# A change to a kernel

A Trainium2 kernel in raw Bass. Each change is traced through the code before it is run; then its result is given, and at the end why.

## The inputs

From the reference program:

~~~python
kernel_name = 'mk_prb_d1_jaxref_r8_047af4'
~~~

The reference program's inputs, by name, type and shape:

~~~text
L0_attn_x: float32 [2, 1024, 128]
L0_attn_qkv_w: float32 [384, 128]
L0_attn_qkv_b: float32 [384]
L0_attn_out_w: float32 [128, 128]
L0_attn_out_b: float32 [128]
L0_ffn_ew: float32 [6, 3]
L0_ffn_act_w: float32 [6]
L0_ffn_We: float32 [20, 128, 128]
L0_ffn_be: float32 [20, 128]
L0_ffn_Wq: float32 [6, 128, 128]
L0_ffn_Wk: float32 [6, 128, 128]
L0_ffn_Wv: float32 [6, 128, 128]
L0_ffn_Wo: float32 [6, 128, 128]
L0_ffn_ln_g: float32 [128]
L0_ffn_ln_b: float32 [128]
~~~

## The kernel

This version passes the check below. Parts that the changes do not touch are left out, as marked.

~~~python
import concourse.bass as bass
from concourse import mybir
from contextlib import ExitStack
F32 = mybir.dt.float32
BF16 = mybir.dt.bfloat16
ACT = mybir.ActivationFunctionType
ALU = mybir.AluOpType
AX = mybir.AxisListType
D = 128
NB, S = 2, 1024
T = NB * S
TT = T // 128
TB = S // 128
CH = 512
NCH = S // CH
HA, DA = 16, 8
HB, DB = 8, 16
NODES, PREV = 6, 5
UP = 8
RING = 4
STAGES = 4
KROW = 96
MROW = KROW
KALL = KROW + 3
STRIP = 32
GQ = 256
VW = 32
LROW = 16
SCALE_A, SCALE_B = DA ** -0.5, DB ** -0.5
EPS_A, EPS_B = 1e-5, 1e-6
MASKED = -1e30
Q_ROWS = [(0, 3, 1), (3, 6, 2), (4, 5, 1)]
K_ROWS = [(2, 5, 1), (1, 6, 4), (0, 1, 1)]
def edges():
    first, out = 0, []
    for c in range(NODES):
        n = min(c + 1, PREV)
        out.append(((first + n - 1, first, first + n // 2), (c, c - n + 1, c - n + 1 + n // 2)))
        first += n
    return out
KEY_TILES = {"A": [[0], [1, 7], [2, 6], [3, 5], [4]], "B": [[j] for j in range(TB)]}
N_TILES = {kind: len(KEY_TILES[kind]) for kind in "AB"}
N_PROBS = {"A": 5, "B": 4}
MT_SLOT = {"A": 1, "B": 3}
def key_tiles(kind, i):
    out, at = [], 0
    for j in KEY_TILES[kind][i]:
        q0 = 128 * j if kind == "A" else 0
        out.append((j, at, q0))
        at += S - q0
    return out
def query_tiles(kind, i):
    if kind == "B":
        return [(i, 0, S)]
    return [(TB - 1 - j, at, at + S - q0) for j, at, q0 in key_tiles(kind, i)]
def width(kind, i):
    return query_tiles(kind, i)[-1][2]
def pieces(kind, i):
    return [(lo, min(lo + CH, width(kind, i))) for lo in range(0, width(kind, i), CH)]
def strip_blocks(kind, g):
    return [g, TB - 1 - g] if kind == "A" else [2 * g, 2 * g + 1]
def block_column(kind, t):
    g = next(g for g in range(S // GQ) if t in strip_blocks(kind, g))
    return g * GQ + strip_blocks(kind, g).index(t) * 128
def last_tile(kind, g):
    return [j for tiles in KEY_TILES[kind] for j in tiles if kind == "B" or j <= max(strip_blocks(kind, g))][-1]
N_PIECES = {k: sum(len(pieces(k, j)) for j in range(N_TILES[k])) for k in "AB"}
NODE_AT = {(4, 4): ("node", 0), (4, 6): ("node", 1)}
PREP_AT = {(1, 1): ("k", 0), (1, 5): ("k", 1), (5, 1): ("q", 0), (5, 5): ("q", 1),
           (6, 1): ("v", 0), (6, 5): ("v", 1)}
PREP_A_AT = {(2, 2): ("k", 0), (3, 2): ("k", 1), (4, 2): ("q", 0), (5, 2): ("q", 1),
             (6, 2): ("v", 0), (6, 4): ("v", 1)}
XA_AT = {(1, 1): ("xa", 0), (1, 5): ("xa", 1), (2, 1): ("xa", 2), (2, 5): ("xa", 3)}
FIN_AT = {(4, 4): ("lnode", 0), (4, 6): ("lnode", 1), (5, 1): ("fin", 0), (5, 5): ("fin", 1)}
TAIL_AT = {(0, 2): ("direct", 0), (0, 4): ("skip", 0), (0, 6): ("skip", 1), (1, 2): ("direct", 1),
           (1, 4): ("contexts", 0), (1, 5): ("contexts", 1), (1, 6): ("turned", 0), (1, 7): ("turned", 1)}
N_LATE = 3
WO = D + 1
START_AT = {(0, 0): ("bias", 1), (0, 1): ("bias", 2), (0, 2): ("bias", 3),
            (0, 4): ("rot", 8), (1, 2): ("rot", 9), (1, 4): ("rot", 10), (2, 2): ("rot", 11),
            (2, 4): ("rot", 12), (3, 2): ("rot", 13), (3, 4): ("rot", 14), (4, 2): ("rot", 15),
            (4, 4): ("va", 2), (5, 2): ("va", 3)}
KINDS = ["A0", "AL", "AZ", "B0", "BL", "BE", "T"]
TIMES = {"A0": 1, "AL": NB * HA // UP - 2, "AZ": 1, "B0": 1, "BL": (NODES - 1) * NB, "BE": 1, "T": 1}
EXTRA = {"A0": START_AT, "AL": {}, "AZ": PREP_A_AT, "B0": PREP_AT, "BL": {**NODE_AT, **PREP_AT},
         "BE": {**XA_AT, **FIN_AT}, "T": {}}
PREPARES = ("AZ", "B0", "BL")
CUT_AT = {**{k: {} for k in ("A0", "AL", "BE", "T")}, "AZ": {3: [0], 4: [1], 5: [2], 6: [3]},
          "B0": {1: [0], 2: [1], 5: [2], 6: [3]}, "BL": {1: [0], 2: [1], 5: [2], 6: [3]}}
READ_AT = {"B0": {2: [0], 3: [1]}, "BL": {2: [0]}, "BE": {2: [0]}}
SPREAD_AT = {"B0": 4, "BL": 3, "BE": 3, "T": 0}
NORM_AT = {"B0": 7, "BL": 4, "BE": 4}
STEPS = {k: 3 if k == "T" else UP for k in KINDS}
TURNS = {k: N_TILES["A"] if k[0] == "A" else TB for k in KINDS}
def step_at(kind, which, turn):
    if which is None:
        return None
    turns = [0, 2, 3, 5, 6] if which == "A" and kind[0] != "A" else list(range(N_TILES[which]))
    return turns.index(turn) if turn in turns else None
def which_turns(kind):
    return "A" if kind[0] == "A" else "B"
def kind_at(kind, k, lag):
    if k - lag >= 0:
        return None if kind == "T" else kind[0]
    return {"A0": None, "AL": "A", "AZ": "A", "B0": "A", "BL": "B", "BE": "B", "T": "B"}[kind]
class Count:
    def __init__(self, **per):
        self.per = {k: per.get(k, 0) for k in KINDS}
    def before(self, kind, r):
        n = sum(self.per[x] * TIMES[x] for x in KINDS[:KINDS.index(kind)])
        return n + r * self.per[kind] if TIMES[kind] > 1 and self.per[kind] else n
    def after(self, kind, r):
        return self.before(kind, r) + self.per[kind]
def pieces_before(kind, k):
    return sum(N_PIECES[kind_at(kind, u, 2)] for u in range(k) if kind_at(kind, u, 2))
def steps_before(kind, k, lag):
    return sum(N_TILES[kind_at(kind, u, lag)] for u in range(k) if kind_at(kind, u, lag))
PHASES = Count(A0=1, AL=1, AZ=1, B0=1, BL=1, BE=1)
PIECES = Count(**{k: pieces_before(k, STEPS[k]) for k in KINDS})
MAXIMA = Count(**{k: steps_before(k, UP, 0) for k in KINDS if k != "T"})
ADDED = Count(**{k: steps_before(k, STEPS[k], 2) for k in KINDS})
PREPS = Count(AZ=1, B0=1, BL=1)
PREP_STEPS = Count(**{k: len(EXTRA[k]) for k in ("AZ", "B0", "BL")})
NODE_PHASES = Count(BL=1)
NORMS = Count(B0=NB, BL=1, BE=1, T=1)
CUR_COPIES = Count(BL=4)
CUR_FIRST = 2
FINISH = [(0, TB), (TB, TB // 2), (TB + TB // 2, TB // 2)]
N_CONST = 12 + 2 * RING
def added(kind, r, k):
    if k < -3:
        return ADDED.before(kind, r) - (N_TILES[kind_at(kind, 0, 3)] if kind_at(kind, 0, 3) else 0)
    return ADDED.before(kind, r) + steps_before(kind, k + 3, 2)
def piece_no(kind, k, j):
    which = kind_at(kind, k, 2)
    return pieces_before(kind, k) + sum(len(pieces(which, t)) for t in range(j))
def prep_no(kind, what, w):
    return [v for _, v in sorted(EXTRA[kind].items())].index((what, w)) + 1
def dual_attention_kernel(nc, x, w_qk, w_va, w_oa, b_a, out_b, cos, sin, ew, act_w, we_t, we_q,
                          be, wq, wk, wv, wo, ln_g, ln_b, out):
    ctx = ExitStack()
    with ctx:
        def sb(name, shape, dt=F32):
            return ctx.enter_context(nc.sbuf_tensor(name, shape, dt))
        def pb(name, shape, dt=F32):
            return ctx.enter_context(nc.psum_tensor(name, shape, dt))
        def sem(name):
            return ctx.enter_context(nc.semaphore(name))
        qk_dram = {"A": nc.dram_tensor("dram_qk_a", (2, 6, NB * HA * DA, S), BF16).ap(),
                   "B": nc.dram_tensor("dram_qk_b", (2, 6, NB * HB * DB, S), BF16).ap()}
        raw_dram = {"A": nc.dram_tensor("dram_raw_a", (NB * HA, 128, GQ), F32).ap(),
                    "B": nc.dram_tensor("dram_raw_b", (NB * HB, 128, GQ), F32).ap()}
        rec_dram = {"A": nc.dram_tensor("dram_rec_a", (NB, HA, S), F32).ap(),
                    "B": nc.dram_tensor("dram_rec_b", (NB, HB, S), F32).ap()}
# ... lines 155 to 188 left out
        ewb = sb("ewb", [128, NODES * 3])
        actb = sb("actb", [128, NODES])
        be_sb = sb("be_sb", [128, NODES * 3])
        vbias = sb("vbias", [128, NODES * 3])
        row_o = sb("row_o", [1, 128])
        rec_h = sb("rec_h", [128, TB])
        lng = sb("lng", [128, D])
        lnb = sb("lnb", [128, D])
        stats = sb("stats", [128, TT * 6])
        mv = sb("mv", [128, TT * 2])
        rstd = sb("rstd", [128, TT])
        power = sb("power", [128, TT])
        zeros = sb("zeros", [128, CH])
        fin = sb("fin", [128, T])
# ... lines 203 to 210 left out
        cps = pb("cps", [128, CH])
        misc = pb("misc", [128, CH])
        sems = ("wqk_in wa_in wb_in dve_const pool_const ln_stats ln_pow xn_ready xt_ps xt_sb dve_order rot_ps rot_done "
                "rope_full rope_hi rope_res rope_mid a_low va_ps va_sb comp_ps comp_sb wo_ready bias_ps bias_used x_ready "
                "cur_ready s1_ready max_done max_parts "
                "mt_ready mrow_sb s2_ready exp_done pv_done ctx_sb vs_ready prep_ps prep_full parts_done v_ready "
                "node_ready vsrc_in sums_in ctx_in rec_ready rec_out rec_in ctx_ready last_ctx lnode_ps lnode_sb spread_zero spread_in dir_ps dir_used base_ps base_sb base_t xa_ps xa_done fin_ps fin_sb "
                "fin_stats fin_pow out_ready stored")
        (wqk_in, wa_in, wb_in, dve_const, pool_const, ln_stats, ln_pow, xn_ready, xt_ps, xt_sb, dve_order, rot_ps, rot_done,
         rope_full, rope_hi, rope_res, rope_mid, a_low, va_ps, va_sb, comp_ps, comp_sb, wo_ready, bias_ps,
         bias_used, x_ready, cur_ready, s1_ready, max_done,
         max_parts, mt_ready, mrow_sb, s2_ready, exp_done, pv_done, ctx_sb, vs_ready, prep_ps, prep_full,
         parts_done, v_ready, node_ready, vsrc_in, sums_in, ctx_in, rec_ready, rec_out, rec_in, ctx_ready, last_ctx, lnode_ps, lnode_sb, spread_zero, spread_in,
         dir_ps, dir_used, base_ps, base_sb, base_t, xa_ps,
         xa_done, fin_ps, fin_sb, fin_stats, fin_pow, out_ready, stored) = [sem(n) for n in sems.split()]
        x_in = [sem(f"x_in{n}") for n in range(NB)]
        qk_in = [sem(f"qk_in{n}") for n in range(RING)]
        mrow_in = [sem(f"mrow_in{n}") for n in range(RING)]
        ctx_out = [sem(f"ctx_out{n}") for n in range(2)]
        written = sem("written")
        a_written = [sem(f"a_written{n}") for n in range(STAGES)]
# ... lines 232 to 237 left out
        misc_rows = misc[0:3 * TB, 0:64].bitcast(BF16)
        def need(eng, s, value):
            if isinstance(value, int) and value <= 0:
                return
            eng.wait_ge(s, value)
        def walk(phase):
            phase("A0", 0, 0, 0)
            for r in range(TIMES["AL"]):
                phase("AL", r, 0, 0)
            phase("AZ", 0, 0, 0)
            phase("B0", 0, 0, 1)
            for c in range(1, NODES):
                for b in range(NB):
                    phase("BL", (c - 1) * NB + b, c, b)
            phase("BE", 0, 0, 0)
            phase("T", 0, 0, 1)
        def head_row(kind, r, k, b):
            if kind[0] == "A" or kind == "B0" and k < 0:
                return {"A0": 0, "AL": r * UP + UP, "AZ": 3 * UP, "B0": 4 * UP}[kind] + k
            here = {"B0": 0, "BL": b * -1 + 1, "BE": 1, "T": 0}[kind]
            other = {"B0": 1, "BL": b, "BE": 0, "T": 1}[kind]
            return here * HB + k if 0 <= k < UP else other * HB + k % UP
        block = ctx.enter_context(nc.Block())
        @block.sync
        def _(sp):
            xt = x.rearrange("(t p) d -> p t d", p=128)
            def load_x(h):
                sp.dma_start(xtok[:, h * S:(h + 1) * S].rearrange("p (t d) -> p t d", d=D),
                             xt[:, h * TB:(h + 1) * TB, :]).then_inc(x_in[h], 16)
# ... lines 267 to 286 left out
            def write_parts(which, n, rows, op, w, done, parts_ready, only=(0, 1, 2)):
                for part in only:
                    lo, hi, step = (Q_ROWS, K_ROWS)[op][part]
                    groups = len(range(lo, hi, step))
                    sp.wait_ge(*parts_ready[part])
                    sp.dma_start(qk_dram[which][op, lo:hi:step, rows, w * CH:(w + 1) * CH
                                                ].rearrange("r p s -> p r s"),
                                 parts[n % STAGES][:, part:part + 1, :].broadcast_to([128, groups, CH])
                                 ).then_inc(done, 16)
            def write_a(n, only=(0, 1, 2)):
                b, w, op = n // (2 * NCH), n // 2 % NCH, n % 2
                write_parts("A", n, slice(b * 128, (b + 1) * 128), op, w, a_written[n % STAGES],
                            [(rope_hi, n + 1), (rope_mid, n + 1), (a_low, n + 1)], only)
# ... lines 300 to 307 left out
            def load_unit(kind, r, k, b):
                which = "B" if kind[0] == "B" or (kind, k) == ("AZ", UP) else "A"
                row = 0 if (kind, k) == ("AZ", UP) else head_row(kind, r, k, b)
                dims, slot = (DA, DB)[which == "B"], k % RING
                if k < UP:
                    need(sp, pv_done, added(kind, r, k - RING))
                else:
                    need(sp, written, 4 * 3 * 16 * PREPS.after(kind, r))
                for op, dst in ((0, qs[slot]), (1, ks[slot])):
                    sp.dma_start(dst[0:6 * dims, :],
                                 qk_dram[which][op, :, bass.ds(row * dims, dims), :]
                                 ).then_inc(qk_in[slot], 16)
# ... lines 320 to 322 left out
            def store(n):
                t0, tiles = FINISH[n]
                sp.wait_ge(out_ready, n + 1)
                sp.dma_start(out.rearrange("(t p) d -> p t d", p=128)[:, t0:t0 + tiles, :],
                             fin[:, t0 * D:(t0 + tiles) * D].rearrange("p (t d) -> p t d", d=D)).then_inc(stored, 16)
            def norm_batches(kind, b):
                return {"B0": [0, 1], "BL": [b], "BE": [0], "T": [1]}.get(kind, [])
            def normed(kind):
                which, heads, width = ("A", HA, DA) if kind == "B0" else ("B", HB, DB)
                return which, heads, heads - N_LATE * (kind == "T"), width
            def read_before(kind, r, b, which_of, what):
                which, heads, some, width = normed(kind)
                cols = heads * S // 128
                for n in which_of:
                    batch = norm_batches(kind, b)[n]
                    raw = raw_dram[which][bass.ds(batch * heads, some), :, :]
                    if what == "sums":
                        sp.dma_start(sums[0:some * S // cols, n * cols:(n + 1) * cols],
                                     raw[:, LROW:128:VW, :].rearrange("h g (a n) -> h g a n", n=cols)
                                     ).then_inc(sums_in, 16)
                        continue
                    dst = ctx_a[:, n * S:(n + 1) * S] if which == "A" else ctx_b
                    for g in range(S // GQ):
                        sp.dma_start(dst[0:some * width, g * GQ:(g + 1) * GQ], raw[:, g * VW:g * VW + width, :]
                                     ).then_inc(ctx_in, 16)
            def spread_reciprocals(kind, r, b):
                which, heads, some, width = normed(kind)
                cols = heads * S // 128
                sp.wait_ge(rec_ready, NORMS.after(kind, r))
                for n, batch in enumerate(norm_batches(kind, b)):
                    sp.dma_start(rec_dram[which][bass.ds(batch, 1), 0:some, :].rearrange("o h (a n) -> (o h a) n", n=cols),
                                 sums[0:some * S // cols, n * cols:(n + 1) * cols]).then_inc(rec_out, 16)
            def read_reciprocals(kind, r, b):
                which, heads, some, width = normed(kind)
                sp.wait_ge(rec_out, 16 * NORMS.after(kind, r))
                for n, batch in enumerate(norm_batches(kind, b)):
                    dst = table[:, n * S:(n + 1) * S] if which == "A" else rec_b[0:some * width, :]
                    src = rec_dram[which][bass.ds(batch, 1), 0:some, :].rearrange("o h n -> (o h) n")
                    sp.dma_start(dst, src.unsqueeze(1).broadcast_to([some, width, S])).then_inc(rec_in, 16)
            def phase(kind, r, c, b):
                ph = PHASES.before(kind, r)
                for k in range(STEPS[kind]):
# ... lines 365 to 377 left out
                        for s in ctx_out if k == min(READ_AT[kind]) else ():
                            sp.wait_ge(s, 16 * (UP // 2) * ph)
                        sp.wait_ge(prep_ps, PREP_STEPS.before(kind, r))
                        read_before(kind, r, b, READ_AT[kind][k], "sums")
                    if kind == "T" and k == SPREAD_AT[kind]:
                        spread_reciprocals(kind, r, b)
                    if k == UP - 1 and kind not in ("A0", "BE", "T"):
                        load_unit(kind, r, UP, b)
                    if kind_at(kind, k, 1):
                        sp.wait_ge(mrow_sb, u)
                        sp.dma_start(qs[(k - 1) % RING][MROW:KALL, :].rearrange("a (i n) -> a i n", n=128),
                                     mrows[(k - 1) % 2][:, :]).then_inc(mrow_in[(k - 1) % RING], 16)
                    if k == SPREAD_AT.get(kind):
# ... lines 391 to 393 left out
                    if kind == "BE" and UP - N_LATE <= k:
                        n = k - (UP - N_LATE)
                        sp.wait_ge(spread_zero, 1)
                        for g in range(4):
                            sp.dma_start(late_wo[g * VW:g * VW + DB, n, g, 0:D], last_wo[k * DB:(k + 1) * DB, :]
                                         ).then_inc(spread_in, 16)
                    if kind == "BE" and k == UP - 1:
                        for n in range(2):
                            sp.wait_ge(ctx_out[n], 16 * ((UP // 2) * (ph + 1) - 1 - n))
                        sp.wait_ge(lnode_ps, NCH)
                        read_before("T", 0, 1, [0], "sums")
                        read_before("T", 0, 1, [0], "contexts")
                    if kind == "A0" and 3 <= k < 3 + 2 * NCH:
                        write_a(2 * NCH + k - 3)
                    if kind == "A0" and k == UP - 1:
                        for s in a_written:
                            sp.wait_ge(s, 2 * 3 * 16)
                    if kind in PREPARES and k == 5:
                        need(sp, node_ready, 2 * NODE_PHASES.after(kind, r))
                        need(sp, prep_ps, PREP_STEPS.before(kind, r))
                        sp.dma_start(vsrc[:, :], srcT[:, bass.ds((c + 1) // 2 * T + b * S, S)]
                                     ).then_inc(vsrc_in, 16)
                    for n in CUT_AT[kind].get(k, []):
                        g = 4 * PREPS.before(kind, r) + n
                        write_parts("B", n, bass.ds(b * 128, 128), 1 - n // 2, n % 2, written,
                                    [(parts_done, 4 * g + 1), (parts_done, 4 * g + 3), (parts_done, 4 * g + 4)])
                    if k == UP - 1 and kind == "A0":
                        load_unit(kind, r, UP, b)
            walk(phase)
            for n in range(1, len(FINISH)):
                store(n)
            sp.wait_ge(stored, 16 * len(FINISH))
            for n in range(2):
                sp.wait_ge(ctx_out[n], 16 * (UP // 2 * (NB * HA // UP + NODES * NB) - 1 - n))
            sp.wait_ge(written, 4 * 3 * 16 * NODES * NB)
            sp.wait_ge(rec_out, 16 * NORMS.after("T", 0))
        @block.gpsimd
        def _(pool):
# ... lines 432 to 463 left out
            def low_part(n):
                pool.wait_ge(rope_mid, n + 1)
                pl.tensor_tensor(parts[n % STAGES][:, 2, :], full[n % STAGES][:, :], parts[n % STAGES][:, 1, :],
                                 ALU.subtract).then_inc(a_low, 1)
            def deviations(n):
                t0, tiles = FINISH[n]
                pool.wait_ge(fin_stats, n + 1)
                pl.tensor_tensor(rstd[:, t0:t0 + tiles], rstd[:, t0:t0 + tiles], power[:, t0:t0 + tiles], ALU.pow
                                 ).then_inc(fin_pow, 1)
            def rest(n):
                pool.wait_ge(rope_hi, n + 1)
                pl.tensor_tensor(full[n % STAGES][:, :], full[n % STAGES][:, :], parts[n % STAGES][:, 0, :],
                                 ALU.subtract).then_inc(rope_res, 1)
# ... lines 477 to 482 left out
            def phase(kind, r, c, b):
                ph = PHASES.before(kind, r)
                for k in range(STEPS[kind]):
                    u = UP * ph + k
                    if kind_at(kind, k, 1):
# ... lines 488 to 491 left out
                        pool.wait_ge(max_parts, 4 * v + 1)
                        pl.tensor_tensor(mres[:, :], nm[:, :], mp[:, 0:TB], ALU.subtract).then_inc(max_parts, 1)
                        pool.wait_ge(max_parts, 4 * v + 2)
                        pl.tensor_tensor(mp[:, TB:2 * TB], mres[:, :], zeros[:, 0:TB], ALU.add).then_inc(max_parts, 1)
                        pool.wait_ge(max_parts, 4 * v + 3)
                        pl.tensor_tensor(mp[:, 2 * TB:3 * TB], mres[:, :], mp[:, TB:2 * TB],
                                         ALU.subtract).then_inc(max_parts, 1)
                    if kind != "T":
                        which = kind[0]
# ... lines 501 to 504 left out
                        if kind in ("A0", "AL") and k == 0:
                            pool.wait_ge(va_sb, TT // 4 if kind == "AL" else TB // 4)
                        if which == "B":
                            pool.wait_ge(v_ready, NCH * PREPS.before(kind, r))
                        src = (vtok_a, vtok_b)[which == "B"][:, :].rearrange("p (t d) -> p t d", d=D)
                        pl.tensor_copy(vs[k % RING][:, :, 0:dims],
                                       src[:, bass.ds(batch * TB, TB), bass.ds(head * dims, dims)]
                                       ).then_inc(vs_ready, 1)
                    if kind == "A0" and k == 0:
                        pool.wait_ge(bias_used, 4)
                        xt3 = xtok[:, :].rearrange("p (t d) -> p t d", d=D)
                        pl.tensor_tensor(xt3, xt3, lnb[:, :].unsqueeze(1).broadcast_to([128, TT, D]), ALU.add
                                         ).then_inc(x_ready, 1)
                    if kind == "A0" and 2 <= k < 2 + 2 * NCH:
                        n = 2 * NCH + k - 2
# ... lines 520 to 566 left out
        def _(act):
            def transposed(g):
                act.wait_ge(xt_ps, g + 1)
                nc.scalar.copy(srcT[:, g * CH:(g + 1) * CH], half[g]).then_inc(xt_sb, 1)
            def high_part(n):
                act.wait_ge(rope_full, n + 1)
                need(act, a_written[n % STAGES], 3 * 16 * (n // STAGES))
                nc.scalar.copy(parts[n % STAGES][:, 0, :], full[n % STAGES][:, :]).then_inc(rope_hi, 1)
            def middle_part(n):
                act.wait_ge(rope_res, n + 1)
                nc.scalar.copy(parts[n % STAGES][:, 1, :], full[n % STAGES][:, :]).then_inc(rope_mid, 1)
            def values_a(g):
                act.wait_ge(va_ps, g + 1)
                nc.scalar.copy(vtok_a[:, g * CH:(g + 1) * CH], half[2 + g]).then_inc(va_sb, 1)
            def products(n):
                for w in range(3):
                    act.wait_ge(comp_ps, n + 1)
                    nc.scalar.activation(comp[:, (5 * n + w) * D:(5 * n + w + 1) * D],
                                         half[n % 4][:, w * D:(w + 1) * D], ACT.Copy,
                                         scale=ewb[:, 3 * n + w:3 * n + w + 1]).then_inc(comp_sb, 1)
# ... lines 587 to 601 left out
            def phase(kind, r, c, b):
                ph = PHASES.before(kind, r)
                for k in range(STEPS[kind]):
                    u = UP * ph + k
                    for i in range(TURNS[kind]):
                        if i == MT_SLOT[which_turns(kind)] + 1 and kind_at(kind, k, 1):
                            act.wait_ge(mt_ready, u)
                            need(act, mrow_in[(k - 3) % RING], 16 * (2 * ph + (k - 3) // RING + 1)
                                 if kind_at(kind, k, 3) else 0)
# ... lines 611 to 613 left out
                        if j is not None:
# ... lines 615 to 618 left out
                            for n, (lo, hi) in enumerate(pieces(which, j)):
                                bank = (piece_no(kind, k, j) + n) % 2
                                act.wait_ge(s2_ready, x0 + n + 1)
                                nc.scalar.activation(buf[:, lo:hi], s2[bank][:, 0:hi - lo], ACT.Exp,
                                                     scale=scale).then_inc(exp_done, 1)
                        if i == 0 and kind_at(kind, k, 3):
                            act.wait_ge(pv_done, added(kind, r, k - 3))
                            if (kind, k) == ("T", 2):
                                act.wait_ge(dir_ps, 1)
                            else:
                                need(act, ctx_out[(k - 3) % 2], 16 * ((UP // 2) * ph + (k - 3) // 2))
                            nc.scalar.copy(csb[(k - 3) % 2][:, :], cps[:, 0:GQ]).then_inc(ctx_sb, 1)
                        if kind == "A0" and 2 <= k < 2 + 2 * NCH and i == 1:
                            high_part(2 * NCH + k - 2)
                        if kind == "A0" and 2 <= k < 2 + 2 * NCH and i == 3:
# ... lines 634 to 637 left out
            def extra(kind, r, c, b, ph, what, w):
                if what == "va":
                    act.wait_ge(va_ps, w + 1)
                    nc.scalar.copy(vtok_a[:, w * CH:(w + 1) * CH], misc[:, :]).then_inc(va_sb, 1)
                elif what == "fin":
                    act.wait_ge(fin_ps, w + 1)
                    nc.scalar.copy(fin[:, w * CH:(w + 1) * CH], misc[:, :]).then_inc(fin_sb, 1)
            walk(phase)
        @block.vector
        def _(dve):
            ve = nc.vector
            order = [0]
            def after(ins):
                order[0] += 1
                ins.then_inc(dve_order, 1)
                dve.wait_ge(dve_order, order[0])
            def moments(src, t0, tiles):
                for t in range(t0, t0 + tiles):
                    last = ve.bn_stats(stats[:, 6 * t:6 * t + 6], src[:, t * D:(t + 1) * D])
                after(last)
                for t in range(t0, t0 + tiles):
                    last = ve.bn_aggr(mv[:, 2 * t:2 * t + 2], stats[:, 6 * t:6 * t + 6])
                after(last)
# ... lines 661 to 702 left out
            def biases(w):
                dve.wait_ge(bias_ps, w + 1)
                if w == 0:
                    ve.tensor_tensor(vbias[:, :], misc[:, 0:3 * NODES], ewb[:, :], ALU.mult).then_inc(bias_used, 1)
                    dve.wait_ge(bias_used, 1)
                    after(ve.tensor_copy(bias_b[:, :], vbias[:, :]))
# ... lines 709 to 718 left out
            def last_moments(n):
                t0, tiles = FINISH[n]
                if n == 0:
                    dve.wait_ge(fin_sb, NCH)
                moments(fin, t0, tiles)
                ve.tensor_scalar_add(rstd[:, t0:t0 + tiles], mv[:, 2 * t0 + 1:2 * (t0 + tiles):2], EPS_B
                                     ).then_inc(fin_stats, 1)
            def finish(n):
                t0, tiles = FINISH[n]
                dve.wait_ge(fin_pow, n + 1)
                for t in range(t0, t0 + tiles):
                    last = ve.tensor_scalar(fin[:, t * D:(t + 1) * D], fin[:, t * D:(t + 1) * D], mv[:, 2 * t:2 * t + 1],
                                            rstd[:, t:t + 1], ALU.subtract, ALU.mult)
                after(last)
                cols = slice(t0 * D, (t0 + tiles) * D)
                f3 = fin[:, cols].rearrange("p (t d) -> p t d", d=D)
                after(ve.tensor_tensor(f3, f3, lng[:, :].unsqueeze(1).broadcast_to([128, tiles, D]), ALU.mult))
                ve.tensor_tensor(fin[:, cols], fin[:, cols], xtok[:, cols], ALU.add).then_inc(out_ready, 1)
            def take_projection(kind, r, c, b, ph, what, w):
                dve.wait_ge(prep_ps, PREP_STEPS.before(kind, r) + prep_no(kind, what, w))
                if what == "v":
                    need(dve, vs_ready, UP * ph)
                    ve.tensor_copy(vtok_b[:, bass.ds(b * TB * D + w * CH, CH)], misc[:, :]).then_inc(v_ready, 1)
                    return
                dve.wait_ge(cur_ready, CUR_FIRST + CUR_COPIES.after(kind, r))
                if what == "node":
                    ve.tensor_scalar(srcT[:, bass.ds(c * T + b * S + w * CH, CH)], misc[:, :], cur_bias[:, 2:3], None,
                                     ALU.add).then_inc(node_ready, 1)
                    return
                need(dve, written, 4 * 3 * 16 * PREPS.before(kind, r))
# ... lines 749 to 751 left out
            def phase(kind, r, c, b):
# ... lines 753 to 755 left out
                for k in range(STEPS[kind]):
                    u = UP * ph + k
                    for i in range(TURNS[kind]):
# ... lines 759 to 789 left out
                        if what == "xa":
                            dve.wait_ge(x_ready, 1)
                            dve.wait_ge(xa_ps, g + 1)
                            ve.tensor_tensor(xtok[:, g * CH:(g + 1) * CH], misc[:, :], xtok[:, g * CH:(g + 1) * CH],
                                             ALU.add).then_inc(xa_done, 1)
            walk(phase)
            def late_head(n, t0, tiles):
                for t in range(t0, t0 + tiles):
                    at = t % 3 * WO
                    if t % 3 == 0 or t == t0:
                        some = min(3 - t % 3, t0 + tiles - t)
                        after(ve.reciprocal(rec_h[:, t:t + some],
                                            late[t // 3][:, at + D:at + D + (some - 1) * WO + 1:WO]))
                    dst = fin[:, S + t * D:S + (t + 1) * D]
                    if n == 0:
                        last = ve.tensor_scalar(dst, late[t // 3][:, at:at + D], rec_h[:, t:t + 1], None, ALU.mult)
                    else:
                        last = ve.scalar_tensor_tensor(dst, late[t // 3][:, at:at + D], rec_h[:, t:t + 1], dst,
                                                       ALU.mult, ALU.add)
                return last
            def take_late(n):
                dve.wait_ge(dir_ps, n + 1)
                last = late_head(n, 0, TB)
                last.then_inc(dir_used, 1)
                dve.wait_ge(dir_used, n + 1)
            dve.wait_ge(sums_in, 16 * NORMS.after("T", 0))
            cols, rows = HB * S // 128, (HB - N_LATE) * 128 // HB
            ve.reciprocal(sums[0:rows, 0:cols], sums[0:rows, 0:cols]).then_inc(rec_ready, 1)
            last_moments(0)
            take_late(0)
            finish(0)
            rows = slice(0, (HB - N_LATE) * DB)
            dve.wait_ge(rec_in, 16 * NORMS.after("T", 0))
            dve.wait_ge(ctx_in, 16 * (S // GQ) * NORMS.after("T", 0))
            for w in range(NCH):
                cols = slice(w * CH, (w + 1) * CH)
                ve.tensor_tensor(ctx_b[rows, cols], ctx_b[rows, cols], rec_b[rows, cols], ALU.mult
                                 ).then_inc(last_ctx, 1)
            take_late(1)
            for w in range(NCH):
                dve.wait_ge(base_ps, w + 1)
                dve.wait_ge(fin_ps, NCH)
                ve.tensor_scalar(full[w][:, :], base[w], bias_b[:, 3 * NODES - 1:3 * NODES], None, ALU.add
                                 ).then_inc(base_sb, 1)
            for w in range(NCH):
                dve.wait_ge(base_t, w + 1)
                tok = slice(S + w * CH, S + (w + 1) * CH)
                after(ve.tensor_tensor(fin[:, tok], base[w], fin[:, tok], ALU.add))
            dve.wait_ge(dir_ps, N_LATE)
            for n in range(1, len(FINISH)):
                after(late_head(N_LATE - 1, FINISH[n][0] - TB, FINISH[n][1]))
                last_moments(n)
            for n in range(1, len(FINISH)):
                finish(n)
        @block.tensor
        def _(pe):
            te = nc.tensor
            def mm(dst, lhsT, rhs, start=True, stop=True):
                return te.matmul(dst, lhsT, rhs, start=start, stop=stop)
            def mm_strips(dst, lhsT, rhs, start=True, stop=True):
                for c0 in range(0, 128, STRIP):
                    last = te.matmul(dst[c0:c0 + STRIP, :], lhsT[:, c0:c0 + STRIP], rhs, start=start, stop=stop,
                                     tile_position=(0, c0))
                return last
            pe.wait_ge(pool_const, 4)
            def transposes(batch):
                for t in range(batch * TB, (batch + 1) * TB):
                    pe.wait_ge(xn_ready, t + 1)
                    last = te.transpose(half[t // 4][:, t % 4 * 128:(t % 4 + 1) * 128], xn[:, t * D:(t + 1) * D],
                                        ident[:, :])
                    if t % 4 == 3:
                        last.then_inc(xt_ps, 1)
            def rotate(m, bank):
                chunk, w = m // 4, m % 4
                mm(bank[:, :], w_a[:, w * D:(w + 1) * D], srcT[:, chunk * CH:(chunk + 1) * CH]).then_inc(rot_ps, 1)
            def values_a(g, bank):
                for t in range(4):
                    last = mm(bank[:, t * D:(t + 1) * D], srcT[:, (4 * g + t) * D:(4 * g + t + 1) * D],
                              w_a[:, 4 * D:5 * D])
                last.then_inc(va_ps, 1)
            def products(n):
                need(pe, va_sb, min(n - 1, 2))
                need(pe, comp_sb, 3 * (n - 3))
                for w in range(3):
                    last = mm(half[n % 4][:, w * D:(w + 1) * D], we_t_sb[:, (3 * n + w) * D:(3 * n + w + 1) * D],
                              w4_sb[:, (w * NODES + n) * D:(w * NODES + n + 1) * D])
                last.then_inc(comp_ps, 1)
# ... lines 877 to 947 left out
            def bank_free(kind, r, k, i, extra):
                uses = [(u, MT_SLOT[which_turns(kind)], 0, "mt", u) for u in range(STEPS[kind]) if kind_at(kind, u, 1)]
                uses = sorted(uses + [(*at, 1, *v) for at, v in EXTRA[kind].items()])
                n = [x[:3] for x in uses].index((k, i, int(extra)))
                if n:
                    need(pe, *release(kind, r, *uses[n - 1][3:]))
                else:
                    need(pe, mrow_sb, UP * PHASES.before(kind, r) - 1)
            def extra(kind, r, c, b, what, w):
# ... lines 957 to 983 left out
                elif what == "xa":
                    pe.wait_ge(ctx_ready, NB)
                    for t in range(4):
                        at = 4 * w // TB * S + block_column("A", (4 * w + t) % TB)
                        last = mm_strips(misc[:, t * D:(t + 1) * D], ctx_a[:, at:at + 128], w_a[:, 5 * D:6 * D])
                    last.then_inc(xa_ps, 1)
                elif what == "lnode":
                    pe.wait_ge(ctx_ready, NORMS.after(kind, r))
                    mm_strips(misc[:, :], last_wo, ctx_b[:, cols], stop=False)
                    mm_strips(misc[:, :], last_we, srcT[:, (NODES - 1) * T + w * CH:(NODES - 1) * T + (w + 1) * CH],
                              start=False).then_inc(lnode_ps, 1)
                else:
                    pe.wait_ge(lnode_sb, w + 1)
                    turned(misc, full[w]).then_inc(fin_ps, 1)
            def turned(bank, src):
                for t in range(4):
                    last = te.transpose(bank[:, t * D:(t + 1) * D], src[:, t * D:(t + 1) * D], ident[:, :])
                return last
            def late_head(n):
                pe.wait_ge(ctx_sb, UP * PHASES.before("T", 0) - N_LATE + n + 1)
                pe.wait_ge(spread_in, 16 * 4 * N_LATE)
                pe.wait_ge(spread_zero, 1 + N_LATE)
                pe.wait_ge(max_done, MAXIMA.before("T", 0))
                need(pe, dir_used, n)
                for t in range(TB):
                    at = t % 3 * WO
                    last = mm(late[t // 3][:, at:at + WO], csb[(UP - N_LATE + n) % 2][:, t % 2 * 128:(t % 2 + 1) * 128],
                              late_wo[:, n, t // 2, :])
                last.then_inc(dir_ps, 1)
            def tail(what, w):
                cols = slice(w * CH, (w + 1) * CH)
                src = (NODES - 1) * T + S + w * CH
                rows = (HB - N_LATE) * DB
                if what == "direct":
                    late_head(w)
                elif what == "skip":
                    pe.wait_ge(mrow_sb, UP * PHASES.before("T", 0))
                    mm_strips(base[w], last_we, srcT[:, src:src + CH], stop=False)
                elif what == "contexts":
                    pe.wait_ge(last_ctx, w + 1)
                    mm_strips(base[w], last_wo[0:rows, :], ctx_b[0:rows, cols], start=False).then_inc(base_ps, 1)
                else:
                    pe.wait_ge(base_sb, w + 1)
                    turned(base[w], full[w]).then_inc(base_t, 1)
            def score_piece(kind, r, k, j, n):
                which = kind_at(kind, k, 2)
# ... lines 1030 to 1083 left out
                        if (k, i) in EXTRA[kind]:
                            bank_free(kind, r, k, i, True)
                            extra(kind, r, c, b, *EXTRA[kind][k, i])
                        if kind == "T" and (k, i) in TAIL_AT:
                            tail(*TAIL_AT[k, i])
            walk(phase)
            late_head(N_LATE - 1)
def rotation_tables():
    import numpy as np
    half = DA // 2
    inv = (1.0 / np.float32(10000.0) ** (np.arange(half, dtype=np.float32) / np.float32(half))).astype(np.float32)
    angles = np.outer(np.arange(S, dtype=np.float32), inv).astype(np.float32)
    cos, sin = np.cos(angles).T, np.sin(angles).T
    cos = np.tile(np.concatenate([cos, cos]), (HA, 1))
    sin = np.tile(np.concatenate([-sin, sin]), (HA, 1))
    return np.ascontiguousarray(cos, dtype=np.float32), np.ascontiguousarray(sin, dtype=np.float32)
def kernel(**inputs):
# ... lines 1101 to 1105 left out
    w, bias = a["attn_qkv_w"], a["attn_qkv_b"]
# ... lines 1107 to 1126 left out
    args = [nc.dram_tensor(f"in_{k}", v.shape, mybir.dt.from_np(v.dtype), kind="ExternalInput").ap()
            for k, v in arrays.items()]
    out = nc.dram_tensor("out", (T, D), F32, kind="ExternalOutput").ap()
# ... lines 1130 to 1133 left out
~~~

## The check

Each version is built for the chip and then run in the instruction-level simulator with its race detector on. The run must end, and the outputs must be finite and agree with the reference within bounds. A version can fail by a data race, a semaphore race, a deadlock, NaN or inf, wrong values, a read of memory that it has not written, or a refusal by the build. The simulator fills memory that was never written with NaN and refuses most reads of bytes that still belong to an earlier tile.

## Change 1, to the kernel above

~~~diff
--- before.py
+++ after.py
@@ -72,8 +72,9 @@
              (6, 2): ("v", 0), (6, 4): ("v", 1)}
 XA_AT = {(1, 1): ("xa", 0), (1, 5): ("xa", 1), (2, 1): ("xa", 2), (2, 5): ("xa", 3)}
 FIN_AT = {(4, 4): ("lnode", 0), (4, 6): ("lnode", 1), (5, 1): ("fin", 0), (5, 5): ("fin", 1)}
-TAIL_AT = {(0, 2): ("direct", 0), (0, 4): ("skip", 0), (0, 6): ("skip", 1), (1, 2): ("direct", 1),
-           (1, 4): ("contexts", 0), (1, 5): ("contexts", 1), (1, 6): ("turned", 0), (1, 7): ("turned", 1)}
+TAIL_AT = {(0, 1): ("direct", 0), (0, 2): ("direct", 1), (0, 4): ("skip", 0), (0, 6): ("skip", 1),
+           (1, 1): ("direct", 2), (1, 2): ("direct", 3), (1, 4): ("contexts", 0), (1, 6): ("contexts", 1)}
+LATE_TILES = [(0, 6), (6, 2)]
 N_LATE = 3
 WO = D + 1
 START_AT = {(0, 0): ("bias", 1), (0, 1): ("bias", 2), (0, 2): ("bias", 3),
@@ -125,7 +126,7 @@
 NORMS = Count(B0=NB, BL=1, BE=1, T=1)
 CUR_COPIES = Count(BL=4)
 CUR_FIRST = 2
-FINISH = [(0, TB), (TB, TB // 2), (TB + TB // 2, TB // 2)]
+FINISH = [(0, TB)] + [(TB + t0, tiles) for t0, tiles in LATE_TILES]
 N_CONST = 12 + 2 * RING
 def added(kind, r, k):
     if k < -3:
@@ -192,6 +193,7 @@
         vbias = sb("vbias", [128, NODES * 3])
         row_o = sb("row_o", [1, 128])
         rec_h = sb("rec_h", [128, TB])
+        shift = sb("shift", [128, TB])
         lng = sb("lng", [128, D])
         lnb = sb("lnb", [128, D])
         stats = sb("stats", [128, TT * 6])
@@ -214,14 +216,14 @@
                 "rope_full rope_hi rope_res rope_mid a_low va_ps va_sb comp_ps comp_sb wo_ready bias_ps bias_used x_ready "
                 "cur_ready s1_ready max_done max_parts "
                 "mt_ready mrow_sb s2_ready exp_done pv_done ctx_sb vs_ready prep_ps prep_full parts_done v_ready "
-                "node_ready vsrc_in sums_in ctx_in rec_ready rec_out rec_in ctx_ready last_ctx lnode_ps lnode_sb spread_zero spread_in dir_ps dir_used base_ps base_sb base_t xa_ps xa_done fin_ps fin_sb "
+                "node_ready vsrc_in sums_in ctx_in rec_ready rec_out rec_in ctx_ready last_ctx lnode_ps lnode_sb spread_zero spread_in dir_ps dir_used shift_ready fin_hat base_ps base_sb base_t xa_ps xa_done fin_ps fin_sb "
                 "fin_stats fin_pow out_ready stored")
         (wqk_in, wa_in, wb_in, dve_const, pool_const, ln_stats, ln_pow, xn_ready, xt_ps, xt_sb, dve_order, rot_ps, rot_done,
          rope_full, rope_hi, rope_res, rope_mid, a_low, va_ps, va_sb, comp_ps, comp_sb, wo_ready, bias_ps,
          bias_used, x_ready, cur_ready, s1_ready, max_done,
          max_parts, mt_ready, mrow_sb, s2_ready, exp_done, pv_done, ctx_sb, vs_ready, prep_ps, prep_full,
          parts_done, v_ready, node_ready, vsrc_in, sums_in, ctx_in, rec_ready, rec_out, rec_in, ctx_ready, last_ctx, lnode_ps, lnode_sb, spread_zero, spread_in,
-         dir_ps, dir_used, base_ps, base_sb, base_t, xa_ps,
+         dir_ps, dir_used, shift_ready, fin_hat, base_ps, base_sb, base_t, xa_ps,
          xa_done, fin_ps, fin_sb, fin_stats, fin_pow, out_ready, stored) = [sem(n) for n in sems.split()]
         x_in = [sem(f"x_in{n}") for n in range(NB)]
         qk_in = [sem(f"qk_in{n}") for n in range(RING)]
@@ -381,7 +383,10 @@
                         read_before(kind, r, b, READ_AT[kind][k], "sums")
                     if kind == "T" and k == SPREAD_AT[kind]:
                         spread_reciprocals(kind, r, b)
-                    if k == UP - 1 and kind not in ("A0", "BE", "T"):
+                    if (kind, r, k) == ("AL", 0, UP - 1):
+                        for s in a_written:
+                            sp.wait_ge(s, 2 * 3 * 16)
+                    if k == UP - 1 and kind not in ("BE", "T"):
                         load_unit(kind, r, UP, b)
                     if kind_at(kind, k, 1):
                         sp.wait_ge(mrow_sb, u)
@@ -405,9 +410,6 @@
                         read_before("T", 0, 1, [0], "contexts")
                     if kind == "A0" and 3 <= k < 3 + 2 * NCH:
                         write_a(2 * NCH + k - 3)
-                    if kind == "A0" and k == UP - 1:
-                        for s in a_written:
-                            sp.wait_ge(s, 2 * 3 * 16)
                     if kind in PREPARES and k == 5:
                         need(sp, node_ready, 2 * NODE_PHASES.after(kind, r))
                         need(sp, prep_ps, PREP_STEPS.before(kind, r))
@@ -417,8 +419,6 @@
                         g = 4 * PREPS.before(kind, r) + n
                         write_parts("B", n, bass.ds(b * 128, 128), 1 - n // 2, n % 2, written,
                                     [(parts_done, 4 * g + 1), (parts_done, 4 * g + 3), (parts_done, 4 * g + 4)])
-                    if k == UP - 1 and kind == "A0":
-                        load_unit(kind, r, UP, b)
             walk(phase)
             for n in range(1, len(FINISH)):
                 store(n)
@@ -510,7 +510,7 @@
                         pl.tensor_copy(vs[k % RING][:, :, 0:dims],
                                        src[:, bass.ds(batch * TB, TB), bass.ds(head * dims, dims)]
                                        ).then_inc(vs_ready, 1)
-                    if kind == "A0" and k == 0:
+                    if kind == "A0" and k == 6:
                         pool.wait_ge(bias_used, 4)
                         xt3 = xtok[:, :].rearrange("p (t d) -> p t d", d=D)
                         pl.tensor_tensor(xt3, xt3, lnb[:, :].unsqueeze(1).broadcast_to([128, TT, D]), ALU.add
@@ -624,7 +624,7 @@
                         if i == 0 and kind_at(kind, k, 3):
                             act.wait_ge(pv_done, added(kind, r, k - 3))
                             if (kind, k) == ("T", 2):
-                                act.wait_ge(dir_ps, 1)
+                                act.wait_ge(dir_ps, len(LATE_TILES))
                             else:
                                 need(act, ctx_out[(k - 3) % 2], 16 * ((UP // 2) * ph + (k - 3) // 2))
                             nc.scalar.copy(csb[(k - 3) % 2][:, :], cps[:, 0:GQ]).then_inc(ctx_sb, 1)
@@ -643,6 +643,13 @@
                     act.wait_ge(fin_ps, w + 1)
                     nc.scalar.copy(fin[:, w * CH:(w + 1) * CH], misc[:, :]).then_inc(fin_sb, 1)
             walk(phase)
+            for n in range(1, len(FINISH)):
+                t0, tiles = FINISH[n]
+                act.wait_ge(shift_ready, n)
+                for t in range(t0, t0 + tiles):
+                    last = nc.scalar.activation(fin[:, t * D:(t + 1) * D], fin[:, t * D:(t + 1) * D], ACT.Identity,
+                                                bias=shift[:, t - TB:t - TB + 1], scale=rstd[:, t:t + 1])
+                last.then_inc(fin_hat, 1)
         @block.vector
         def _(dve):
             ve = nc.vector
@@ -725,11 +732,12 @@
                                      ).then_inc(fin_stats, 1)
             def finish(n):
                 t0, tiles = FINISH[n]
-                dve.wait_ge(fin_pow, n + 1)
-                for t in range(t0, t0 + tiles):
-                    last = ve.tensor_scalar(fin[:, t * D:(t + 1) * D], fin[:, t * D:(t + 1) * D], mv[:, 2 * t:2 * t + 1],
-                                            rstd[:, t:t + 1], ALU.subtract, ALU.mult)
-                after(last)
+                if n == 0:
+                    dve.wait_ge(fin_pow, 1)
+                    for t in range(t0, t0 + tiles):
+                        last = ve.tensor_scalar(fin[:, t * D:(t + 1) * D], fin[:, t * D:(t + 1) * D],
+                                                mv[:, 2 * t:2 * t + 1], rstd[:, t:t + 1], ALU.subtract, ALU.mult)
+                    after(last)
                 cols = slice(t0 * D, (t0 + tiles) * D)
                 f3 = fin[:, cols].rearrange("p (t d) -> p t d", d=D)
                 after(ve.tensor_tensor(f3, f3, lng[:, :].unsqueeze(1).broadcast_to([128, tiles, D]), ALU.mult))
@@ -808,10 +816,10 @@
                                                        ALU.mult, ALU.add)
                 return last
             def take_late(n):
-                dve.wait_ge(dir_ps, n + 1)
-                last = late_head(n, 0, TB)
-                last.then_inc(dir_used, 1)
-                dve.wait_ge(dir_used, n + 1)
+                for p, (t0, tiles) in enumerate(LATE_TILES):
+                    dve.wait_ge(dir_ps, 2 * n + p + 1)
+                    late_head(n, t0, tiles).then_inc(dir_used, 1)
+                    dve.wait_ge(dir_used, 2 * n + p + 1)
             dve.wait_ge(sums_in, 16 * NORMS.after("T", 0))
             cols, rows = HB * S // 128, (HB - N_LATE) * 128 // HB
             ve.reciprocal(sums[0:rows, 0:cols], sums[0:rows, 0:cols]).then_inc(rec_ready, 1)
@@ -835,11 +843,17 @@
                 dve.wait_ge(base_t, w + 1)
                 tok = slice(S + w * CH, S + (w + 1) * CH)
                 after(ve.tensor_tensor(fin[:, tok], base[w], fin[:, tok], ALU.add))
-            dve.wait_ge(dir_ps, N_LATE)
             for n in range(1, len(FINISH)):
-                after(late_head(N_LATE - 1, FINISH[n][0] - TB, FINISH[n][1]))
+                dve.wait_ge(dir_ps, 2 * (N_LATE - 1) + n)
+                after(late_head(N_LATE - 1, *LATE_TILES[n - 1]))
                 last_moments(n)
             for n in range(1, len(FINISH)):
+                t0, tiles = FINISH[n]
+                dve.wait_ge(fin_pow, n + 1)
+                ve.scalar_tensor_tensor(shift[:, t0 - TB:t0 - TB + tiles], mv[:, 2 * t0:2 * (t0 + tiles):2], -1.0,
+                                        rstd[:, t0:t0 + tiles], ALU.mult, ALU.mult).then_inc(shift_ready, 1)
+            for n in range(1, len(FINISH)):
+                dve.wait_ge(fin_hat, n)
                 finish(n)
         @block.tensor
         def _(pe):
@@ -999,13 +1013,14 @@
                 for t in range(4):
                     last = te.transpose(bank[:, t * D:(t + 1) * D], src[:, t * D:(t + 1) * D], ident[:, :])
                 return last
-            def late_head(n):
+            def late_head(m):
+                n, (t0, tiles) = m // 2, LATE_TILES[m % 2]
                 pe.wait_ge(ctx_sb, UP * PHASES.before("T", 0) - N_LATE + n + 1)
                 pe.wait_ge(spread_in, 16 * 4 * N_LATE)
                 pe.wait_ge(spread_zero, 1 + N_LATE)
                 pe.wait_ge(max_done, MAXIMA.before("T", 0))
-                need(pe, dir_used, n)
-                for t in range(TB):
+                need(pe, dir_used, m - 1)
+                for t in range(t0, t0 + tiles):
                     at = t % 3 * WO
                     last = mm(late[t // 3][:, at:at + WO], csb[(UP - N_LATE + n) % 2][:, t % 2 * 128:(t % 2 + 1) * 128],
                               late_wo[:, n, t // 2, :])
@@ -1087,7 +1102,10 @@
                         if kind == "T" and (k, i) in TAIL_AT:
                             tail(*TAIL_AT[k, i])
             walk(phase)
-            late_head(N_LATE - 1)
+            for w in range(NCH):
+                tail("turned", w)
+            for p in range(len(LATE_TILES)):
+                late_head(2 * (N_LATE - 1) + p)
 def rotation_tables():
     import numpy as np
     half = DA // 2
~~~

### Trace

1. The diff in order.
- `TAIL_AT`: "direct" becomes four pieces at (0,1), (0,2), (1,1), (1,2). "contexts" sit at (1,4) and (1,6). "turned" leaves the table.
- `LATE_TILES = [(0, 6), (6, 2)]`. `FINISH` becomes (0,8), (8,6), (14,2).
- New SBUF tensor `shift` [128,8]; new semaphores `shift_ready`, `fin_hat`.
- SP: the `a_written` wait moves from A0 k=7 to AL r=0 k=7; A0's `load_unit(…, UP, …)` moves up in step 7.
- Pool: the `xtok` plus `lnb` add moves from A0 k=0 to k=6.
- ACT: the `dir_ps` wait at (T,2) goes from 1 to 2; after the walk ACT normalises the `FINISH` 1 and 2 tiles.
- DVE: `finish` normalises only n=0; `take_late` runs in two pieces; `shift` is computed; `fin_hat` is awaited.
- PE: `late_head(m)` by piece; "turned" and pieces 4, 5 follow the walk.

2. Names. The semaphore string and the unpacking tuple both put `shift_ready, fin_hat` between `dir_used` and `base_ps`, so no later name shifts. `shift` adds 32 bytes per partition; the total cannot be formed.

3. Late banks. Tile t goes to `late[t // 3]`: piece 0 has t=0..5, so late[0] and late[1]; piece 1 has t=6,7, so late[2] only. Can DVE read one bank while PE writes it? PE writes m=2 (head 1, piece 0) after `need(pe, dir_used, 1)`. `dir_used` is 1 once DVE finished head 0 piece 0, the only earlier reader of late[0..1]. m=3 needs 2, which follows head 0 piece 1 (late[2]). m=4 needs 3, m=5 needs 4. m=0 and m=1 need nothing from `dir_used`, and `max_done` at `MAXIMA.before("T", 0)` covers earlier maxima. Each reuse is ordered at bank grain. The Trainium skill's PSUM page makes bank × quadrant the unit to guard, and the cut at tile 6 respects that.

4. `start=True` on each late matmul clears bits across its bank, but not data. No group there accumulates with a second matmul, so neighbouring tiles keep their values.

5. DVE side of the pieces. `take_late(0)` waits `dir_ps` 1, 2; `take_late(1)` waits 3, 4; the last loop waits 4+1=5 and 4+2=6. PE raises `dir_ps` once per m, six in all. In `late_head(n, 6, 2)` t=6 has t%3==0, `some`=min(3,2)=2, so rec_h[6:8] is filled. For (0,6), fills happen at t=0 and t=3. All eight columns are written before use. The fin writes of one head are followed by `dve.wait_ge(dir_used, 2*n+p+1)` before the next head reads `dst`.

6. `csb` reuse. Head 0 reads csb[5%2]=csb[1], head 1 csb[0], head 2 csb[1]. ACT overwrites csb[1] at (T,2). The new wait is 2, both pieces of head 0, which PE issues at (0,1) and (0,2). That closes the overwrite.

7. Does "direct" at (0,1) or (1,1) come too early? Piece 0 needs `ctx_sb` = UP*ph-2, raised by ACT at T k=0 i=0 after `pv_done` at `ADDED.before`, all counted before T. Before that copy ACT needs tile 0's exponentials, whose scores PE would place in turn 0. Piece 2 at (1,1) needs ACT's copy at k=1, which needs eight more `pv_done`. The PV placement is in lines left out; the tail call stands at the end of the turn, so a lag of one or two turns is still satisfied. No printed line shows a cycle.

8. Deadlock through DVE. Piece 2 at (1,1) waits `dir_used` 1, which DVE raises after its own walk, `sums_in`, `last_moments(0)` and `dir_ps` 1. Reads of sums were issued in BE k=7. DVE then waits `dir_ps` 2, issued at (0,2). `finish(0)` comes next, then `last_ctx`, which needs `rec_in`, from SP after `rec_ready`. `take_late(1)` needs `dir_ps` 3, 4 from (1,1), (1,2), ahead of "contexts" at (1,4). PE gets `last_ctx` 1 and 2 before DVE reaches `take_late(1)`. `base_sb` 1, 2 follow `base_ps` 1, 2; then "turned" after the walk raises `base_t` 1, 2. PE goes on to m=4 and m=5 with `dir_used` already 4, and `ctx_sb` full from ACT's k=2 copy. The chain ends.

9. Moving "turned" past k=2: it writes `base[w]` after `base_sb` w+1, which follows DVE's read of `base[w]`. The definition of `base` is left out, but the relative order of contexts, turned and the last head is as before.

10. Deviations and shift. For n=1, t0=8, tiles=6: mv[16:28:2] has 6 entries, rstd[8:14] has 6, shift[0:6]. For n=2: mv[28:32:2], rstd[14:16], shift[6:8], two each. `mv` is completed by `after` in `moments`; `rstd` is read after `fin_pow` n+1. The value is -mean*rstd, and ACT computes rstd*x + shift = (x-mean)*rstd. The skill's ScalarE page gives `func(scale * in + bias)` with per-partition pointers and lists identity as a filler in every table set.

11. Ordering of ACT's pass. ACT waits `shift_ready` n, attached to the DVE op that follows `fin_pow`, so Pool's `rstd` and the fenced `fin` writes are covered. Could DVE meet half-normalised tiles? `fin_hat` is on the last of 6 or 2 activations. ScalarE's queue is strict FIFO according to the PSUM page, and the increment sits on an engine instruction, so completion of the last covers its predecessors. DVE waits `fin_hat` n before `finish(n)`. Stores wait `out_ready` n+1, and the ranges tile 0..15 without a gap.

12. `a_written`. Heads 0..15 are batch 0. A0's load of UP is row 8, qk rows 64..71: batch 0, not touched by `write_a(4..7)`. AL r=0 k=7 loads row 0+8+8=16, rows 128..135: batch 1, first read, now just behind the wait for 96. `write_a` ran at A0 k=3..6, so 96 is reachable. The earlier loads inside AL r=0 are in lines left out; with UP loaded at UP-1 they reach at most head 15.

13. Is slot 0 free at A0's earlier load? Unit 4 scored in step 6. The `k < UP` branch is not taken, so its `pv_done` need is absent, and the former position stood after `sp.wait_ge(mrow_sb, u)`. The new position is the one AL already uses; the guard, if any, lies in lines 365 to 377, left out. This remains the least proven point.

14. Pool's move. At k=6 the add still waits `bias_used` 4, the printed reader is `xa` in BE behind `x_ready`, and the split work at `2 <= k < 6` is already over. Moving later adds no earlier read, and the final add of `xtok` follows `xa` on DVE.

15. Weighing: no certain fault on printed lines. The riskiest new access is ACT's in-place rewrite of `fin` beside DVE's; it is closed by `act.wait_ge(shift_ready, n)` and `dve.wait_ge(fin_hat, n)`. The remaining doubt is A0's earlier slot-0 load, where a data race would be the failure. The forecast is that the version passes.

Verdict before the run: it passes the check (chance of passing: 80 in 100).

### Result

The version passed the check. It also gave the right result on a Trainium2 chip.

## Why change 1 passed

A near version failed with a data race:

~~~text
PsumBankConflict: PSUM bank conflict (core 0): DVE READ(s1_1) and the earlier PE WRITE(s1_1) both use PSUM bank 3, partitions 0-31, and nothing orders them: the earlier instruction is PE instruction #21177 and engine DVE is only synchronized with PE instructions through #21164.
Prior Instruction I-37670 :  PE Matmult wait:S[max_done]>=928 out=[dt.float32@s1_1_set+770:[[1024, 128], [1, 129]]] in=[dt.float32@ctx_a_set+258:[[2048, 128], [1, 129]], dt.float32@csb1_set+128:[[256, 128], [1, 128]]] start_tensor_calc=True stop_tensor_calc=True tile_size=(128, 128) tile_position=(0, 0) 
[cut]
~~~

From that version to this one:

~~~diff
--- before.py
+++ after.py
@@ -75,5 +75,5 @@
 TAIL_AT = {(0, 1): ("direct", 0), (0, 2): ("direct", 1), (0, 4): ("skip", 0), (0, 6): ("skip", 1),
            (1, 1): ("direct", 2), (1, 2): ("direct", 3), (1, 4): ("contexts", 0), (1, 6): ("contexts", 1)}
-LATE_TILES = [(0, 5), (5, 3)]
+LATE_TILES = [(0, 6), (6, 2)]
 N_LATE = 3
 WO = D + 1
~~~

The easiest place to break is the cut between the two pieces of a late head. `need(pe, dir_used, m - 1)` asks nothing for m=1, so PE may write piece 1 while DVE, released by `dir_ps` 1, still reads piece 0. Since tile t goes to `late[t // 3]`, `LATE_TILES = [(0, 6), (6, 2)]` gives piece 0 `late[0]` and `late[1]`, and piece 1 only `late[2]`. Rewrites by the next head are held: m=2 waits for `dir_used` 1, m=3 for 2, m=4 for 3, m=5 for 4.

With `[(0, 5), (5, 3)]`, piece 1 begins with tile 5, which shares `late[1]` with tiles 3 and 4. The message fits. The write at `s1_1_set+770` is 512+258, and 258 is `5 % 3 * WO`. It reads `csb1_set+128`, the odd-tile half of csb[1]. `ctx_a_set+258` equals 2*129, `late_wo` group 5//2 of head 0, if `late_wo` starts at that set's offset 0 (its definition is left out). So the writer is likely head 0, m=1. The wait printed on it is `max_done`>=928; the other waits of `late_head` for m=1 (`ctx_sb`, `spread_in`, `spread_zero`) do not cover DVE's read of piece 0 either, and DVE reads the same bank 3. The columns differ, but the bank does not. The message reports a bank conflict, and the Trainium skill's PSUM page likewise makes bank × quadrant the unit. The cut at 6, together with the m-1 wait, keeps every overlapping pair in different banks.

The trace in hindsight. The forecast was right. Step 3 decided it: it placed tiles 0 to 5 in late[0] and late[1], tiles 6 and 7 in late[2], and checked each `dir_used` wait at bank grain. Step 11 infers completion of the earlier activations from a strict FIFO queue, which is more than the page's words say. Steps 7, 9, 12 and 13 leaned partly on left-out lines: the PV placement, the definition of `base`, the earlier loads, and the guard of slot 0 in A0's earlier load. The pass settles those doubts for the simulator: its race detector found no unordered load and the run ended. The chip run gave the right result, which does not by itself prove the ordering of each.

To carry over. When a PSUM producer is split so that it may run one piece ahead of its reader, map every tile index to its bank and check that the cut falls on a bank boundary, because disjoint columns of one bank still conflict.
